# A change to a kernel

A Trainium2 kernel in raw Bass. Each change is traced through the code before it is run; then its result is given, and at the end why.

## The inputs

From the reference program:

~~~python
kernel_name = 'mk_decoder_postln_d4_seqx_r4_60b82e'
~~~

The reference program's inputs, by name, type and shape:

~~~text
x: float32 [8, 100, 256]
ctx_1024: float32 [8, 361, 256]
mask_SxS_bc0: bool [100, 100]
mask_Bx1xSxS2_ik0: int32 [8, 1, 100, 361]
L0_attn_Wq: float32 [256, 256]
L0_attn_Wk: float32 [256, 256]
L0_attn_Wv: float32 [256, 256]
L0_attn_Wo: float32 [256, 256]
L0_xattn_Wq: float32 [256, 256]
L0_xattn_bq: float32 [256]
L0_xattn_Wk: float32 [256, 256]
L0_xattn_bk: float32 [256]
L0_xattn_Wv: float32 [256, 256]
L0_xattn_bv: float32 [256]
L0_xattn_Wp: float32 [256, 256]
L0_xattn_bp: float32 [256]
L0_ffn_weight: float32 [256, 256]
L0_ffn_ln_gamma: float32 [256]
L0_ffn_ln_beta: float32 [256]
L1_attn_w_in: float32 [1024, 256]
L1_attn_w_conv: float32 [512, 1, 4]
L1_attn_w_xproj: float32 [96, 512]
L1_attn_w_dt: float32 [512, 64]
L1_attn_b_dt: float32 [512]
L1_attn_A_log: float32 [512, 16]
L1_attn_D: float32 [512]
L1_attn_w_out: float32 [256, 512]
L1_xattn_Wq: float32 [256, 1024]
L1_xattn_bq: float32 [1024]
L1_xattn_Wk: float32 [256, 1024]
L1_xattn_bk: float32 [1024]
L1_xattn_Wv: float32 [256, 1024]
L1_xattn_bv: float32 [1024]
L1_xattn_Wo: float32 [1024, 256]
L1_xattn_bo: float32 [256]
L1_ffn_wq: float32 [256, 256]
L1_ffn_wk: float32 [256, 256]
L1_ffn_wv: float32 [256, 256]
L1_ffn_wp: float32 [256, 256]
L1_ffn_wo: float32 [256, 256]
L1_ffn_ln1_g: float32 [256]
L1_ffn_ln1_b: float32 [256]
L1_ffn_ln2_g: float32 [256]
L1_ffn_ln2_b: float32 [256]
L1_ffn_sel_w: float32 [256, 32]
L1_ffn_keys: float32 [32, 256, 128]
L1_ffn_values: float32 [32, 128, 256]
L2_attn_norm_w: float32 [256]
L2_attn_Wq: float32 [256, 256]
L2_attn_Wk: float32 [256, 256]
L2_attn_Wv: float32 [256, 256]
L2_attn_Wbeta: float32 [8, 256]
L2_attn_bbeta: float32 [8]
L2_attn_Wig: float32 [8, 256]
L2_attn_big: float32 [8]
L2_attn_Wog: float32 [8, 256]
L2_attn_bog: float32 [8]
L2_attn_Wout: float32 [256, 256]
L2_attn_bout: float32 [256]
L2_xattn_Wq: float32 [256, 256]
L2_xattn_Wk: float32 [256, 256]
L2_xattn_Wv: float32 [256, 256]
L2_xattn_hist_W: float32 [256, 512]
L2_xattn_hist_b: float32 [512]
L2_xattn_hist_ln_g: float32 [512]
L2_xattn_hist_ln_b: float32 [512]
L2_xattn_ctx_W1: float32 [512, 128]
L2_xattn_ctx_b1: float32 [128]
L2_xattn_ctx_W2: float32 [128, 1]
L2_xattn_ctx_b2: float32 [1]
L2_xattn_kg_W1: float32 [512, 256]
L2_xattn_kg_b1: float32 [256]
L2_xattn_kg_ln_g: float32 [256]
L2_xattn_kg_ln_b: float32 [256]
L2_xattn_kg_W2: float32 [256, 144]
L2_xattn_kg_b2: float32 [144]
L2_xattn_proj_W: float32 [256, 256]
L2_xattn_proj_b: float32 [256]
L2_ffn_gate_w: float32 [15, 256]
L2_ffn_fc1_w: float32 [15, 512, 256]
L2_ffn_fc1_b: float32 [15, 512]
L2_ffn_geglu_mult: float32 [15, 256]
L2_ffn_fc2_w: float32 [15, 256, 256]
L2_ffn_fc2_b: float32 [15, 256]
L2_ffn_s_fc1_w: float32 [1024, 256]
L2_ffn_s_fc1_b: float32 [1024]
L2_ffn_s_geglu_mult: float32 [512]
L2_ffn_s_fc2_w: float32 [256, 512]
L2_ffn_s_fc2_b: float32 [256]
L3_attn_wqk: float32 [256, 256]
L3_attn_wov: float32 [256, 256]
L3_xattn_W_q: float32 [256, 256]
L3_xattn_W_k: float32 [256, 256]
L3_xattn_W_v: float32 [256, 256]
L3_xattn_W_o: float32 [256, 256]
L3_ffn_g_shared: float32 [256]
L3_ffn_W1_s: float32 [2, 256, 1024]
L3_ffn_b1_s: float32 [2, 1024]
L3_ffn_W2_s: float32 [2, 1024, 256]
L3_ffn_b2_s: float32 [2, 256]
L3_ffn_g_routed: float32 [256]
L3_ffn_W1_r: float32 [8, 256, 1024]
L3_ffn_b1_r: float32 [8, 1024]
L3_ffn_W2_r: float32 [8, 1024, 256]
L3_ffn_b2_r: float32 [8, 256]
L3_ffn_centroids: float32 [256, 8]
~~~

## The kernel

This version passes the check below. Parts that the changes do not touch are left out, as marked.

~~~python
from collections import namedtuple
from contextlib import ExitStack, contextmanager
import numpy as np
import concourse.bass as bass
import concourse.mybir as mybir
F32 = mybir.dt.float32
F32R = mybir.dt.float32r
I32 = mybir.dt.int32
U8 = mybir.dt.uint8
ALU = mybir.AluOpType
ACT = mybir.ActivationFunctionType
AX = mybir.AxisListType
B, S, D = 8, 100, 256
KEYS = 361
P = 128
KT = D // P
TOK = B * S
KROWS = 121
# ... lines 19 to 71 left out
def norm_sum_vector(dve, st, s, y, x_b, bias, j=0):
    steps = 1 if bias is None else 2
    dve.wait_ge(s.y_ready, j + 1)
    dve.tensor_tensor(st.resid[:, j, :], y, x_b, ALU.add).then_inc(s.resid_ready, 1)
    if bias is not None:
        dve.wait_ge(s.resid_ready, j * steps + 1)
        dve.tensor_tensor(st.resid[:, j, :], st.resid[:, j, :], bias, ALU.add).then_inc(s.resid_ready, 1)
    dve.wait_ge(s.resid_ready, (j + 1) * steps)
    norm_stats_vector(dve, st, s, j)
def norm_stats_vector(dve, st, s, j=0):
# ... lines 82 to 84 left out
def normalise_vector(dve, st, s, j=0, gain=None, shift=None):
# ... lines 86 to 96 left out
def rstd_pool(pool, st, s, j=0, eps=1e-5):
# ... lines 98 to 101 left out
def store_pool(pool, st, s, x_b, j=0):
    pool.wait_ge(s.xnew_ready, j + 1)
    pool.tensor_copy(x_b, st.xnew[:, j, :]).then_inc(s.x_stored, 1)
def turn_tensor(pe, st, s, bank, j=0):
    pe.wait_ge(s.xnew_ready, j + 1)
    for k in range(KT):
        last = pe.transpose(st.ps[:, bank, k * S:(k + 1) * S], st.xnew[:, j, k * P:(k + 1) * P], st.ident[0:S, 0:S])
    last.then_inc(s.xnew_turned, 1)
def store_scalar(act, st, s, bank, xt_b, j=0):
    act.wait_ge(s.xnew_turned, j + 1)
    act.activation(xt_b, st.ps[:, bank, 0:KT * S].rearrange("p (k t) -> p k t", k=KT), ACT.Copy)
def all_batches(nc, ctx, st, name):
    def sb(n, shape):
        return ctx.enter_context(nc.sbuf_tensor(f"{name}_{n}", shape, F32))
    wide = State()
    wide.ps, wide.ident, wide.minus_half, wide.xnew = st.ps, st.ident, st.minus_half, st.X
# ... lines 118 to 128 left out
def attention(nc, st, name, heads, hd, cross, w, bias=None, plus_one=False, mask=None, mask_dram=None,
# ... lines 130 to 138 left out
    groups = heads // pg
    steps = groups * per_turn
# ... lines 141 to 171 left out
        for i, (kind, part) in enumerate(parts):
            table[-1 if j == 0 else (j - 1) * groups + i * (groups - 1) // len(parts)].append((kind, j, part))
    through = [x for n in sorted(table) for x in table[n] if x[0] not in ("o", "norm")]
    place = {x: c for c, x in enumerate(through)}
    side_bank = lambda x: 6 + place[x] % 2
    with ExitStack() as ctx:
        def sb(n, shape, dt=F32):
            return ctx.enter_context(nc.sbuf_tensor(f"{name}_{n}", shape, dt))
# ... lines 180 to 216 left out
        with turns_of(nc, B // per_turn) as turn, stage_sems(nc, sems + NORM_SEMS, looped=B > per_turn) as s, nc.Block(no_gpsimd_drain=True) as block:
# ... lines 218 to 245 left out
            def _(sp):
                for j in range(per_turn):
# ... lines 248 to 252 left out
                    if bd is not None:
                        if j >= 2:
                            sp.wait_ge(s.masked_ready, (j - 1) * groups)
# ... lines 256 to 258 left out
            def _(pool):
                def tokens(j):
                    if not whole:
                        pool.tensor_copy(xcur[:, j], xT[:, :, batch(j), :]).then_inc(s.xcur_ready, 1)
                    if cross and not whole:
                        pool.tensor_copy(ctx_cur[:, j], st.ctxT[:, batch(j), :, :]).then_inc(s.ctx_ready, 1)
# ... lines 265 to 324 left out
            def _(pe):
                def issue(x):
# ... lines 327 to 344 left out
                    elif kind == "v":
                        t, col = part
                        rows = min(krows, nk - t * krows)
# ... lines 348 to 422 left out
                for n in sorted(table):
# ... lines 424 to 429 left out
                    if conv and 0 <= n < steps - 1:
                        scores(n + 1)
                    if conv and 0 <= n - 2 < steps:
# ... lines 433 to 437 left out
            def _(act):
                def copy_out(x):
# ... lines 440 to 455 left out
                    elif kind == "v":
                        t, col = part
                        rows = min(krows, nk - t * krows)
                        step = act.activation(vals[0:rows, j % nv, t, col:col + vw], st.ps[0:rows, bank, 0:vw], ACT.Copy)
# ... lines 460 to 465 left out
                def first_taps(n):
                    j, g = divmod(n, groups)
# ... lines 468 to 476 left out
                def exponentials(n):
                    j, g = divmod(n, groups)
# ... lines 479 to 485 left out
                for n in sorted(table):
                    if conv and 0 <= n < steps:
                        first_taps(n)
                    if conv and 0 <= n - turn_lag < steps:
                        copy_probs(act, n - turn_lag)
                    if 0 <= n - lag < steps:
# ... lines 492 to 496 left out
            def _(dve):
                def copy_out(x):
# ... lines 499 to 508 left out
                    elif kind == "v":
                        t, col = part
                        rows = min(krows, nk - t * krows)
                        dve.tensor_tensor(vals[0:rows, j % nv, t, col:col + vw], st.ps[0:rows, bank, 0:vw], bias["v"][0:rows, col:col + vw],
# ... lines 513 to 520 left out
                def convolve(n):
                    j, g = divmod(n, groups)
# ... lines 523 to 541 left out
                def maxima(n):
                    j, g = divmod(n, groups)
# ... lines 544 to 547 left out
                    rows = score_tile(n)
                    if masked:
# ... lines 550 to 562 left out
                        dve.tensor_tensor(s_sb[:, n % 2], rows, m, ALU.add).then_inc(s.masked_ready, 1)
                        dve.wait_ge(s.masked_ready, n + 1)
                        rows = s_sb[:, n % 2]
                    dve.tensor_reduce(nmax[:, j, g * pg:(g + 1) * pg], rows, AX.X, ALU.max, negate=True).then_inc(s.max_ready, 1)
                def outputs(j):
# ... lines 568 to 574 left out
                    dve.wait_ge(s.values_done, (j + 1) * groups)
# ... lines 576 to 581 left out
                for n in sorted(table):
                    if conv and 0 <= n < steps:
                        mask_scores(n)
                    if not conv and 0 <= n < steps:
                        maxima(n)
                    if not conv and 0 <= n - turn_lag < steps:
                        copy_probs(dve, n - turn_lag)
                    if conv and 0 <= n - 1 < steps:
                        convolve(n - 1)
                    if conv and 0 <= n - lag < steps:
# ... lines 592 to 602 left out
def quad_attention(nc, st, name, w, bias=None, plus_one=False, rope=None, mask_dram=None):
    H, HD = 16, 16
    quads = B * QUADS
    T = 3
    rows = [min(KROWS, KEYS - t * KROWS) for t in range(T)]
    S_BANK, T_BANK, O_BANK, SIDE = 0, 4, 6, 7
    HALF = B // 2
    with ExitStack() as ctx:
        def sb(n, shape, dt=F32):
            return ctx.enter_context(nc.sbuf_tensor(f"{name}_{n}", shape, dt))
# ... lines 613 to 633 left out
        with stage_sems(nc, sems + NORM_SEMS) as s, nc.Block(no_gpsimd_drain=True) as block:
# ... lines 635 to 732 left out
            def _(pe):
                def project(x):
# ... lines 735 to 744 left out
                    elif kind == "k":
                        for k in range(KT):
                            last = pe.matmul(st.ps[:, bank, 0:KEYS], w.k[:, k, part * P:(part + 1) * P], st.ctxT[:, j, k, :],
                                             start=(k == 0), stop=(k == KT - 1))
                        last.then_inc(s.k_ready, 1)
                    else:
                        for k in range(KT):
                            last = pe.matmul(st.ps[0:rows[part], bank, 0:D], st.ctxT[:, j, k, part * KROWS:part * KROWS + rows[part]], w.v[:, k, :],
# ... lines 753 to 774 left out
                def scores(h):
                    n, a = divmod(h, 2)
                    j, u = divmod(n, QUADS)
                    m, par = divmod(u, 2)
# ... lines 779 to 796 left out
                def turn(h):
                    n, a = divmod(h, 2)
# ... lines 799 to 808 left out
                def values(n):
                    j, u = divmod(n, QUADS)
                    m, par = divmod(u, 2)
# ... lines 812 to 848 left out
            def _(act):
# ... lines 850 to 870 left out
                def exponentials(h):
                    n, a = divmod(h, 2)
# ... lines 873 to 886 left out
                def copy_turned(h):
                    n, a = divmod(h, 2)
# ... lines 889 to 905 left out
            def _(dve):
                def copy_out(x):
# ... lines 908 to 936 left out
                    elif kind == "v":
# ... lines 938 to 940 left out
                        n = rows[part]
# ... lines 942 to 955 left out
                def maxima(h):
                    n, a = divmod(h, 2)
# ... lines 958 to 976 left out
                def copy_turned(h):
                    n, a = divmod(h, 2)
# ... lines 979 to 1004 left out
                for h in range(last):
                    j, i = divmod(h, 2 * QUADS)
# ... lines 1007 to 1020 left out
def self_heads(nc, st, name, w, bias=None, mask=None, conv=None, xT=None, inner=None, between=None):
# ... lines 1022 to 1024 left out
    HALF = B // 2
    AHEAD, STAGED = 3, 3
    LOADED = B - 1
    xT = st.XT if xT is None else xT
    with ExitStack() as ctx:
        def sb(n, shape, dt=F32):
            return ctx.enter_context(nc.sbuf_tensor(f"{name}_{n}", shape, dt))
# ... lines 1032 to 1044 left out
        staged = sb("staged", [S, STAGED, H // 2, REL]) if between else None
# ... lines 1046 to 1053 left out
        with stage_sems(nc, sems + NORM_SEMS) as s, nc.Block(no_gpsimd_drain=True) as block:
# ... lines 1055 to 1092 left out
            staged_tile = lambda part, i: staged[:, part // 2 % STAGED, 4 * (part % 2) + 2 * i:4 * (part % 2) + 2 * i + 2, :].rearrange("q h r -> q (h r)")
            def wait_staged(eng, part):
                unit = part // 2
                if unit >= STAGED:
                    eng.wait_ge(bd_stored[unit % STAGED], 16 * (unit // STAGED))
            def load(sp, j):
                for unit in (2 * j, 2 * j + 1):
                    sp.wait_ge(bd_stored[unit % STAGED], 16 * (unit // STAGED + 1))
# ... lines 1101 to 1103 left out
            if between:
                @block.sync
                def _(sp):
                    for j in range(B):
                        if j >= AHEAD:
                            load(sp, j - 1)
                        for unit in (2 * j, 2 * j + 1):
                            sp.wait_ge(s.bd_first_copied, 2 * unit + 2)
                            sp.wait_ge(s.bd_second_copied, 2 * unit + 2)
                            sp.dma_start(between.rows(j)[:, (unit % 2) * (H // 2):(unit % 2 + 1) * (H // 2), :], staged[:, unit % STAGED]).then_inc(bd_stored[unit % STAGED], 16)
# ... lines 1114 to 1144 left out
            def _(pe):
# ... lines 1146 to 1175 left out
                def positions(part):
                    j, q = divmod(part, 4)
# ... lines 1178 to 1195 left out
                def scores(j):
# ... lines 1197 to 1207 left out
                    for n in range(G):
                        m, par = divmod(n, 2)
# ... lines 1210 to 1214 left out
                def convolve(g):
                    j, r = divmod(g, G)
# ... lines 1217 to 1235 left out
                def values(j):
# ... lines 1237 to 1241 left out
                    for n in range(G):
                        m, par = divmod(n, 2)
# ... lines 1244 to 1305 left out
            def _(act):
# ... lines 1307 to 1326 left out
                def exponentials(g):
                    j, r = divmod(g, G)
# ... lines 1329 to 1336 left out
                def copy_turned(g):
                    j, r = divmod(g, G)
# ... lines 1339 to 1383 left out
            def _(dve):
# ... lines 1385 to 1401 left out
                def keep(g):
                    j, r = divmod(g, G)
# ... lines 1404 to 1409 left out
                def maxima(g):
                    j, r = divmod(g, G)
# ... lines 1412 to 1427 left out
                def copy_turned(g):
                    j, r = divmod(g, G)
# ... lines 1430 to 1500 left out
def wide_heads(nc, st, name, w, bias):
    H, HD, PAIRS, T = 16, 64, 8, 3
    rows = [min(KROWS, KEYS - t * KROWS) for t in range(T)]
# ... lines 1504 to 1524 left out
    with ExitStack() as ctx:
        def sb(n, shape, dt=F32):
            return ctx.enter_context(nc.sbuf_tensor(f"{name}_{n}", shape, dt))
# ... lines 1528 to 1544 left out
        with stage_sems(nc, sems + NORM_SEMS) as s, nc.Block(no_gpsimd_drain=True) as block:
# ... lines 1546 to 1579 left out
            def _(pe):
                def on_the_side(x):
# ... lines 1582 to 1591 left out
                    elif kind == "v":
                        j, u = divmod(n, 2)
                        wide = rows[part] + 1
# ... lines 1595 to 1615 left out
                def scores(p):
                    j, m = divmod(p, PAIRS)
# ... lines 1618 to 1635 left out
                def values(p):
                    half, i = divmod(p, PER_HALF)
# ... lines 1638 to 1643 left out
                    for t in range(T):
                        for r in range(2):
                            last = pe.matmul(o_tile[HD * r:HD * (r + 1), i * S:(i + 1) * S], vals[0:rows[t], half % 2, t, i * P + r * HD:i * P + (r + 1) * HD],
                                             probsT[0:rows[t], p % 2, r, t * S:(t + 1) * S], start=(t == 0), stop=(t == T - 1), tile_position=(0, HD * r))
# ... lines 1648 to 1667 left out
            def _(act):
# ... lines 1669 to 1674 left out
                def exponentials(p):
                    j, m = divmod(p, PAIRS)
# ... lines 1677 to 1697 left out
                def cut_context(j):
                    if j >= 2:
                        act.wait_ge(s.v_ready, T * 2 * (j - 1))
                    act.activation(r(x_high[:, j % 2, :, 0:KEYS]), st.ctxT[:, j], ACT.Copy).then_inc(s.x_high_set, 1)
# ... lines 1702 to 1723 left out
            def _(dve):
                def copy_out(x):
# ... lines 1726 to 1735 left out
                    elif kind == "v":
# ... lines 1737 to 1739 left out
                        dve.tensor_copy(vals[0:rows[part], n % 2, part, :], st.ps[0:rows[part], bank, 0:VW]).then_inc(s.v_copied, 1)
# ... lines 1741 to 1764 left out
                def rest_of_context(j):
# ... lines 1766 to 1768 left out
                    dve.tensor_tensor(r(x_low[:, j % 2, :, 0:KEYS]), st.ctxT[:, j], x_high[:, j % 2, :, 0:KEYS], ALU.subtract).then_inc(s.x_low_set, 1)
# ... lines 1770 to 1793 left out
def l0_ffn(nc, st, dram):
# ... lines 1795 to 1797 left out
    with ExitStack() as ctx:
        def sb(n, shape, dt=F32):
            return ctx.enter_context(nc.sbuf_tensor(f"l0f_{n}", shape, dt))
# ... lines 1801 to 1898 left out
def l1_attn(nc, st, dram):
    DIN, NS, R, TAPS = 512, 16, 64, 4
    M = DIN // P
    HALF = TOK // 2
# ... lines 1903 to 1909 left out
    with ExitStack() as ctx:
        def sb(n, shape, dt=F32):
            return ctx.enter_context(nc.sbuf_tensor(f"l1a_{n}", shape, dt))
        hs = sb("hs", [P, M, TOK])
        gate = sb("gate", [P, M, TOK])
        xdbl = sb("xdbl", [R + 2 * NS, TOK])
        delta = sb("delta", [P, M, TOK])
        with ExitStack() as ctx2:
            def sb2(n, shape, dt=F32):
                return ctx2.enter_context(nc.sbuf_tensor(f"l1a_{n}", shape, dt))
            hpad = sb2("hpad", [P, M, B, pad + S])
            vraw, ev, lg = (sb2(n, [P, M, TOK]) for n in ("vraw", "ev", "lg"))
            er = sb2("er", [P, M, TOK])
            with stage_sems(nc, ["hpad_zero", "proj_ready", "hs_raw", "gate_done", "conv_step", "hs_done", "xdbl_ready",
# ... lines 1924 to 1932 left out
                def _(pe):
# ... lines 1934 to 1944 left out
                    for j in range(2):
                        for k in range(M):
                            last = pe.matmul(st.ps[0:R + 2 * NS, j, 0:HALF], w_xp[:, k, :], hs[:, k, j * HALF:(j + 1) * HALF],
# ... lines 1948 to 1950 left out
                    for m in range(M):
# ... lines 1952 to 1955 left out
                        for j in range(2):
                            last = pe.matmul(st.ps[:, 4 + 2 * (m % 2) + j, 0:HALF], st.w["m_dt"][0:R + 2 * NS, m * P:(m + 1) * P],
# ... lines 1958 to 1960 left out
                def _(act):
# ... lines 1962 to 1976 left out
                    act.activation(xdbl[:].rearrange("p (j t) -> p j t", j=2), st.ps[0:R + 2 * NS, 0:2, 0:HALF], ACT.Copy).then_inc(s.xdbl_done, 1)
# ... lines 1978 to 1990 left out
                @block.vector
                def _(dve):
                    for m in range(M):
                        dve.wait_ge(s.hs_raw, m + 1)
                        acc = hs[:, m, :].rearrange("p (b t) -> p b t", t=S)
                        dve.tensor_scalar(acc, hpad[:, m, :, 0:S], w_conv[:, m, 0:1], None, ALU.mult).then_inc(s.conv_step, 1)
                        for j in range(1, TAPS):
                            dve.wait_ge(s.conv_step, TAPS * m + j)
                            dve.scalar_tensor_tensor(acc, hpad[:, m, :, j:j + S], w_conv[:, m, j:j + 1], acc,
                                                     ALU.mult, ALU.add).then_inc(s.conv_step, 1)
                    for m in range(M):
                        rest = er[:, m, :]
                        dve.wait_ge(s.exp_done, m + 1)
                        dve.tensor_scalar(rest, ev[:, m, :], 1.0, 1.0, ALU.add, ALU.subtract).then_inc(s.sp_step, 1)
                        dve.wait_ge(s.sp_step, 3 * m + 1)
                        dve.tensor_tensor(rest, ev[:, m, :], rest, ALU.subtract).then_inc(s.sp_step, 1)
                        dve.wait_ge(s.sp_step, 3 * m + 2)
                        dve.wait_ge(s.v_done, m + 1)
                        dve.scalar_tensor_tensor(rest, vraw[:, m, :], 0.0, rest, ALU.max, ALU.add).then_inc(s.sp_step, 1)
                    for m in range(M):
                        dve.wait_ge(s.sp_step, 3 * m + 3)
                        dve.wait_ge(s.log_done, m + 1)
                        dve.tensor_tensor(delta[:, m, :], lg[:, m, :], er[:, m, :], ALU.add).then_inc(s.delta_done, 1)
        halves = lambda t: t[:].rearrange("p m (j t) -> p m j t", j=2)
        hs_h, gate_h, delta_h = halves(hs), halves(gate), halves(delta)
        rows_dram = nc.dram_tensor("l1a_rows_spilled", (2, NS, 2, HALF), F32).ap()
# ... lines 2017 to 2051 stand in the diff
                def _(sp):
                    for c in range(2):
                        sp.dma_start(rows_dram[:, :, c, :].rearrange("j i t -> i j t"),
                                     xdbl[R + c * NS:R + (c + 1) * NS, :].rearrange("i (j t) -> i j t", j=2)).then_inc(s.rows_stored, 16)
                    def store_key(u):
                        sp.wait_ge(s.key_copied, u + 1)
                        sp.dma_start(st.keys64[u], key_sb[:, u % STAGED, :]).then_inc(key_stored[u % STAGED], 16)
# ... lines 2059 to 2078 stand in the diff
                        pool.tensor_tensor(zc[:, n % DONE, :], z(n), rows[:, g % RING, 1, :], ALU.mult).then_inc(s.zc_pool, 1)
# ... lines 2080 to 2092 stand in the diff
                        if on_pool(n):
                            times_c(n)
                @block.scalar
                def _(act):
                    def copy_key(u):
                        if u == 0:
                            act.wait_ge(st.pack_loaded[4], 16)
                        if u >= STAGED:
                            act.wait_ge(key_stored[u % STAGED], 16 * (u // STAGED))
                        act.wait_ge(s.key_ready, u + 1)
                        act.activation(key_sb[:, u % STAGED, :], key_bank(u), ACT.Identity, bias=st.w["a4bk"][:, u % 8:u % 8 + 1]).then_inc(s.key_copied, 1)
                    for n in range(steps):
                        j, i, m, g = step(n)
                        if n >= 2:
                            act.wait_ge(s.scan_done, n - 1)
# ... lines 2108 to 2116 stand in the diff
                    def times_c(n):
                        j, i, m, g = step(n)
                        wait_rows(dve, g)
                        dve.wait_ge(s.scan_done, n + 1)
                        if n >= DONE:
                            dve.wait_ge(s.sum_done, n - DONE + 1)
# ... lines 2123 to 2129 stand in the diff
                        dve.tensor_tensor(tile, hs_h[:, m, j, :], tile, ALU.mult).then_inc(s.tile_done, 1)
                    for n in range(steps):
                        dve.wait_ge(s.da_reset, n + 1)
                        dve.wait_ge(s.dbx_ready, n + 1)
                        if on_pool(n):
                            if n >= 6:
                                dve.wait_ge(s.zc_pool, pool_before(n) - 1)
                        elif dve_before(n) >= 2:
                            dve.wait_ge(s.zc_dve, dve_before(n) - 1)
# ... lines 2139 to 2167 stand in the diff
            def _(pool):
                for j in range(B):
                    rstd_pool(pool, wide, s, j)
            @block.tensor
            def _(pe):
                for j in range(B):
                    for k in range(M):
                        last = pe.matmul(st.ps[0:S, j, 0:D], gate[:, k, j * S:(j + 1) * S], w_out[:, k, :], start=(k == 0), stop=(k == M - 1))
                    last.then_inc(s.y_ready, 1)
                for j in range(B):
                    turn_tensor(pe, wide, s, j, j)
            @block.scalar
            def _(act):
                for j in range(B):
                    store_scalar(act, wide, s, j, st.XT[:, :, j, :], j)
            @block.vector
            def _(dve):
                all_norms_vector(dve, wide, s, lambda j: norm_sum_vector(dve, wide, s, st.ps[0:S, j, 0:D], st.X[:, j, :], None, j))
GATE_SEMS = ["logits_ready", "score_ready", "score_step", "top_ready", "picked_ready", "left_ready", "gate_step",
             "gate_ready", "gate_turned", "gateT_stored", "first_loaded"]
class Gate:
    def __init__(self, nc, ctx, name, experts, top, ones_in_front, ones_behind, turns_per_gate=1):
        def sb(n, shape):
            return ctx.enter_context(nc.sbuf_tensor(f"{name}_{n}", shape, F32))
        self.experts, self.top, self.front = experts, top, ones_in_front
        self.marks = 8 - top
        self.width = ones_in_front + experts + ones_behind
# ... lines 2195 to 2242 left out
def experts(nc, st, name, kind, units, weights_in, gate, gate_row, inputs, b2, routed=None):
    HALF = TOK // 2
# ... lines 2245 to 2252 left out
    with ExitStack() as ctx:
        def sb(n, shape, dt=F32):
            return ctx.enter_context(nc.sbuf_tensor(f"{name}_{n}", shape, dt))
# ... lines 2256 to 2267 left out
        with stage_sems(nc, sems) as s, nc.Block(no_gpsimd_drain=True) as block:
# ... lines 2269 to 2301 left out
            def _(sp):
                def body(i, _):
                    for sl in sorted({sl for _, sl, _ in tiles_of(i)}):
# ... lines 2305 to 2313 left out
                        sp.dma_start(gates[sl][:], gate_rows[gate_row(i, sl)].partition_broadcast(P)).then_inc(gates_loaded[sl], 16)
# ... lines 2315 to 2456 left out
def experts_tail(nc, st, name, out=None):
# ... lines 2458 to 2492 left out
class Routes:
    SLOTS = 4
    def __init__(self, nc, ctx, st, name, experts, top, units, first_unit, unit_cols, constants, spare):
        def sb(n, shape, dt=F32):
            return ctx.enter_context(nc.sbuf_tensor(f"{name}_{n}", shape, dt))
# ... lines 2498 to 2501 left out
        self.steps = constants[0:S, 0:ROW_TILES]
        self.below = constants[0:S, ROW_TILES:ROW_TILES + E * E].rearrange("s (e f) -> s e f", e=E)
        self.numbers = constants[0:S, ROW_TILES + E * E:ROW_TILES + E * E + self.tiles]
        self.before, self.ones = sb("before", [S, S]), sb("ones", [S, S])
# ... lines 2506 to 2517 left out
        self.rows = nc.dram_tensor(f"{name}_rows", (self.tiles * P, D), F32).ap()
# ... lines 2519 to 2528 left out
    def sync_clear(self, sp, s):
        sp.wait_ge(s.constants_set, 1)
        src = self.zeros.unsqueeze(1).to_broadcast([P, self.tiles, D])
        sp.dma_start(self.rows.rearrange("(i p) d -> p i d", p=P), src).then_inc(self.cleared, 16)
    def tensor_rank(self, pe, st, s):
# ... lines 2534 to 2539 left out
        for b in range(B - 1):
            rest = [S, B - 1 - b, self.experts]
            last = pe.matmul(C[:, b + 1:B, :], self.ones[:], self.sel[:, b, :].unsqueeze(1).to_broadcast(rest), start=False, stop=(b == B - 2))
# ... lines 2543 to 2546 left out
    def vector_route(self, dve, st, s, gate):
# ... lines 2548 to 2550 left out
        dve.tensor_tensor(self.over[:], total.unsqueeze(2).to_broadcast([S, E, ROW_TILES]),
                          self.steps.unsqueeze(1).to_broadcast([S, E, ROW_TILES]), ALU.is_gt).then_inc(s.route_step, 1)
# ... lines 2553 to 2586 left out
    def pool_scatter(self, pool):
        pool.wait_ge(self.cleared, 16)
        for b in range(B):
            for k in range(self.top):
                pool.indirect_dma_start(self.rows, bass.IndirectOffsetOnAxis(self.row[:, b, k:k + 1], 0),
# ... lines 2592 to 2601 left out
def routed_experts(nc, st, routes, gain):
    N, R = routes.tiles, routes.SLOTS
# ... lines 2604 to 2607 left out
    with ExitStack() as ctx:
        def sb(n, shape, dt=F32):
            return ctx.enter_context(nc.sbuf_tensor(f"{name}_routed_{n}", shape, dt))
# ... lines 2611 to 2616 left out
        sems = [f"rows_loaded{i}" for i in range(ROW_SLOTS)] + ["x_turned", "x_cut", "x_split", "w1_cut", "w1_split", "w2_cut", "w2_split",
                "h_ready", "gelu_done", "h_cut", "h_split", "second_done", "y_copied"]
        with stage_sems(nc, sems) as s, nc.Block(no_gpsimd_drain=True) as block:
            rows_loaded = [s.rows_loaded0, s.rows_loaded1, s.rows_loaded2, s.rows_loaded3, s.rows_loaded4, s.rows_loaded5]
# ... lines 2621 to 2624 left out
            y_bank = lambda i: st.ps[:, 2 + i % 2, 0:D]
# ... lines 2626 to 2631 left out
            def _(sp):
                def load_rows(i):
                    after(sp, s.x_turned, i - ROW_SLOTS + 1)
                    sp.dma_start(x_rows[:, i % ROW_SLOTS, :], routes.rows[i * P:(i + 1) * P, :]).then_inc(rows_loaded[i % ROW_SLOTS], 16)
# ... lines 2636 to 2653 left out
            def _(pe):
                def turn_rows(i):
                    pe.wait_ge(rows_loaded[i % ROW_SLOTS], 16 * (i // ROW_SLOTS + 1))
# ... lines 2657 to 2674 left out
                def second(u):
# ... lines 2676 to 2680 left out
                    for j in range(4):
                        hi, lo = r(h_high[u % 2][:, j, :]), r(h_low[u % 2][:, j, :])
                        pe.matmul(y_bank(i), hi, r(w2(w_low, u, j)), start=(h == 0 and j == 0), stop=False)
                        pe.matmul(y_bank(i), hi, r(w2(w_high, u, j)), start=False, stop=False)
                        last = pe.matmul(y_bank(i), lo, r(w2(w_high, u, j)), start=False, stop=(h == 1 and j == 3))
# ... lines 2686 to 2721 left out
            def _(dve):
# ... lines 2723 to 2735 left out
                def copy_results(i):
                    dve.wait_ge(s.second_done, 2 * (i + 1))
                    after(dve, routes.stored[i % 2], 16 * (i // 2))
                    dve.tensor_copy(y_rows[i % 2][:], y_bank(i)).then_inc(s.y_copied, 1)
# ... lines 2740 to 2758 left out
def routed_tail(nc, st, routes, out=None):
# ... lines 2760 to 2819 left out
        st.yT = sb("yT", [P, KT, TOK])
# ... lines 2821 to 2865 left out
def l3_ffn(nc, st, dram):
    E, TOP, EPS = 8, 2, float(np.finfo(np.float32).eps)
    with ExitStack() as ctx:
        sb = lambda n, shape: ctx.enter_context(nc.sbuf_tensor(f"l3f_{n}", shape, F32))
        st.yT = sb("yT", [P, KT, TOK])
# ... lines 2871 to 2873 left out
        routes = Routes(nc, ctx, st, "l3f", E, TOP, dram["l3_ffn_units"], 8, KT * 2 * P + 2 * D + 2, st.w["f11route"], st.ctxT[:].rearrange("p b k n -> p (b k n)"))
        xn = routes.xn
        with ExitStack() as ctx2:
            sb2 = lambda n, shape: ctx2.enter_context(nc.sbuf_tensor(f"l3f_{n}", shape, F32))
            ss, ms, rrms = sb2("ss", [S, B]), sb2("ms", [S, B]), sb2("rrms", [S, B])
# ... lines 2879 to 2939 left out
def l1_ffn(nc, st, dram):
# ... lines 2941 to 2945 left out
    with ExitStack() as ctx:
        sb = lambda n, shape: ctx.enter_context(nc.sbuf_tensor(f"l1f_{n}", shape, F32))
        x2T = sb("xT", [P, KT, B, S])
        with ExitStack() as ctx2:
            sb2 = lambda n, shape: ctx2.enter_context(nc.sbuf_tensor(f"l1f_{n}", shape, F32))
            pT = sb2("pT", [P, KT, REL])
# ... lines 2952 to 2987 left out
            self_heads(nc, st, "l1f", weights(st, "f5"), xT=x2T, inner=InnerNorm(st.w["f5g2"][0:S, :], st.w["f5s2"][0:S, :], x2T),
                       between=Between(pT=pT, rows=position_rows, skewed=skewed))
        st.yT = sb("yT", [P, KT, TOK])
# ... lines 2991 to 3016 left out
def l2_attn(nc, st, dram):
# ... lines 3018 to 3026 left out
    with ExitStack() as ctx:
        def sb(n, shape):
            return ctx.enter_context(nc.sbuf_tensor(f"l2a_{n}", shape, F32))
# ... lines 3030 to 3179 left out
def l2_xattn(nc, st, dram):
    H, C, TAPS, NT, EPS = 16, 512, 9, 3, 1e-5
# ... lines 3182 to 3189 left out
    with ExitStack() as ctx:
        sb = lambda n, shape, dt=F32: ctx.enter_context(nc.sbuf_tensor(f"l2x_{n}", shape, dt))
        keep, mask_add = sb("keep", [S, S]), sb("mask_add", [S, S])
        with ExitStack() as ctx2:
            sb2 = lambda n, shape: ctx2.enter_context(nc.sbuf_tensor(f"l2x_{n}", shape, F32))
            KEPT = 6
            eh, sq = sb2("eh", [P, KEPT, CT, KEYS]), sb2("sq", [P, 2, CT, KEYS])
            sq_sum, g1T, aw = sb2("sq_sum", [P, 2, KEYS]), sb2("g1T", [P, 2, KEYS]), sb2("aw", [P, 4, KEYS])
            hvar, hrstd, rstd_wide = sb2("hvar", [KROWS, 2, NT]), sb2("hrstd", [KROWS, 2, NT]), sb2("rstd_wide", [KROWS, 2, NT, P])
            awmax, awsum, awinv, ccT = sb2("awmax", [P, B]), sb2("awsum", [P, B]), sb2("awinv", [P, B]), sb2("ccT", [P, CT, B])
            w_mean, b_sum, b_centred = sb2("w_mean", [P, KT]), sb2("b_sum", [P, 1]), sb2("b_centred", [P, CT])
            w2_wide, ones = sb2("w2_wide", [P, P]), sb2("ones", [P, P])
            ZERO_ROWS = 100
            zeros = sb2("zeros", [ZERO_ROWS, B * LINE // ZERO_ROWS])
# ... lines 3204 to 3209 left out
            with stage_sems(nc, sems) as s, nc.Block(no_gpsimd_drain=True) as block:
# ... lines 3211 to 3241 left out
                def _(pe):
                    def project(n):
                        for c in range(CT):
                            if n >= 1:
                                pe.wait_ge(s.eh_copied, CT * (n - 1) + c + 1)
                            for k in range(KT):
                                last = pe.matmul(st.ps[:, c, 0:KEYS], w_hist[:, k, c * P:(c + 1) * P], st.ctxT[:, n, k, :], start=(k == 0), stop=(k == KT - 1))
# ... lines 3249 to 3390 left out
            kp, kpT, kern8 = sb2("kp", [B, D]), sb2("kpT", [P, KT, B]), sb2("kern8", [B, H, TAPS])
            kstats, kmv, kvar, krstd = sb2("kstats", [B, 6]), sb2("kmv", [B, 2]), sb2("kvar", [B, 1]), sb2("krstd", [B, 1])
            kmax, ksum = sb2("kmax", [B, H]), sb2("ksum", [B, H])
            net_rows = sb2("net_rows", [B, 3 * D + W2])
# ... lines 3395 to 3397 left out
            sems = ["k1_ready", "kp_step", "kvar_done", "krstd_done", "kp_normed", "kp_done", "kp_turned", "kpT_done", "k2_ready", "kern_step",
                    "kern_exp", "kern8_done", "taps_stored", "mask_loaded", "rows_loaded", "keep_done"]
            with stage_sems(nc, sems) as s, nc.Block(no_gpsimd_drain=True) as block:
                @block.sync
                def _(sp):
                    sp.dma_start(net_rows[:], dram["kernel_net_rows"]).then_inc(s.rows_loaded, 16)
# ... lines 3404 to 3435 left out
                def _(dve):
                    dve.wait_ge(s.rows_loaded, 16)
# ... lines 3438 to 3507 left out
def rows_on_partitions(*parts):
    rows = np.concatenate(parts)
    return np.concatenate([rows, np.zeros((P - len(rows), rows.shape[1]), rows.dtype)])
# ... lines 3511 to 3522 left out
    mult = np.concatenate([a["L2_ffn_geglu_mult"], np.stack([sm[:f], sm[f:]])])
# ... lines 3524 to 3537 left out
def pack_plan():
    T = lambda n: (lambda a: k_major(a[n].T))
# ... lines 3540 to 3601 left out
def program(nc, dram, out, stages):
    plan = pack_plan()
    st = State()
    with ExitStack() as ctx:
        def sb(n, shape, dt=F32):
            return ctx.enter_context(nc.sbuf_tensor(n, shape, dt))
        st.X = sb("X", [S, B, D])
        st.XT = sb("XT", [P, KT, B, S])
        st.ctxT = sb("ctxT", [P, B, KT, KEYS])
        st.ps = ctx.enter_context(nc.psum_tensor("ps", [P, 8, BANK], F32))
        st.resid, st.xnew = sb("resid", [S, TURN, D]), sb("xnew", [S, TURN, D])
        st.stats, st.meanvar = sb("stats", [S, TURN, 6]), sb("meanvar", [S, TURN, 2])
        st.vareps, st.rstd = sb("vareps", [S, TURN]), sb("rstd", [S, TURN])
        st.minus_half = sb("minus_half", [P, 1])
        st.tables = sb("tables_sb", [P, sum(n for _, n in TABLES)])
        ends = np.cumsum([n for _, n in TABLES])
        st.ident, st.causal, st.causal_high, heads16, heads64, st.quarter16, st.minus_quarter16 = (st.tables[:, int(end) - n:int(end)] for (_, n), end in zip(TABLES, ends))
        st.head_mask = {16: heads16, 64: heads64}
        st.w = {}
# ... lines 3621 to 3633 left out
        pack_loaded = {i: ctx.enter_context(nc.semaphore(f"pack{i}_loaded")) for i in packs}
        st.routing = [ctx.enter_context(nc.semaphore(f"routing{i}")) for i in range(4 + Routes.SLOTS)]
        st.x_out, st.out = ctx.enter_context(nc.semaphore("x_out")), out
        st.pack_loaded = pack_loaded
        st.keys64 = nc.dram_tensor("l1x_keys", (8 * B, P, KEYS), F32).ap()
        SETS.append(SemaphoreSets(nc))
        with nc.Block(no_gpsimd_drain=True) as block:
            @block.sync
            def _(sp):
                sp.dma_start(packs[stages[0]], dram[f"pack{stages[0]}"]).then_inc(pack_loaded[stages[0]], 16)
# ... lines 3644 to 3650 left out
        for n, i in enumerate(stages):
            if n == 0:
                nc.sync.dma_start(st.ctxT[:], dram["ctx_features"]).then_inc(ctx_loaded, 16)
            if n + 1 < len(stages):
                nxt = stages[n + 1]
                nc.sync.dma_start(packs[nxt], dram[f"pack{nxt}"]).then_inc(pack_loaded[nxt], 16)
            for eng in (nc.tensor, nc.vector, nc.scalar, nc.gpsimd):
                eng.wait_ge(pack_loaded[i], 16)
# ... lines 3659 to 3706 left out
~~~

## The check

Each version is built for the chip and then run in the instruction-level simulator with its race detector on. The run must end, and the outputs must be finite and agree with the reference within bounds. A version can fail by a data race, a semaphore race, a deadlock, NaN or inf, wrong values, a read of memory that it has not written, or a refusal by the build. The simulator fills memory that was never written with NaN and refuses most reads of bytes that still belong to an earlier tile. The race detector takes semaphore waits and drains, with what follows from them, as order. Queue order serves between TensorE's matmuls and transposes, except in the row-tile case below; on another engine it does not order a compute instruction's write after an earlier compute instruction's read, whatever the distance. It also counts as data races, when nothing orders them, two engines on one PSUM bank and 32-partition quadrant, reads included; two matmuls from different row tiles of one tiling mode into one bank and quadrant; and two Pool instructions in which different Q7 cores both read or both write the same 16 partitions, the cores being counted from each operand's start partition. A wait on an engine's compute instruction covers its earlier compute instructions. Most reads of SBUF or PSUM bytes last written under another tensor's name are refused, padding included.

## Change 1, to the kernel above

~~~diff
--- before.py
+++ after.py
@@ -2017,35 +2017,38 @@
         with ExitStack() as ctx2:
             def sb2(n, shape):
                 return ctx2.enter_context(nc.sbuf_tensor(f"l1a_{n}", shape, F32))
-            BUFS, RING = 4, 4
+            BUFS, RING = 4, 6
             rows = sb2("rows", [P, RING, 2, HALF])
             DONE = 8
             dbx, zc = sb2("dbx", [P, BUFS, HALF]), sb2("zc", [P, DONE, HALF])
-            z_dve, z_pool = sb2("z_dve", [P, 2, HALF]), sb2("z_pool", [P, 2, HALF])
-            KEY_TILES, STAGED, KEY_LAG = 8 * B, 3, 6
+            z_pool = sb2("z_pool", [P, 2, HALF])
+            KEY_TILES, KEYS_AHEAD, STAGED, KEY_LAG = 8 * B, 6, 3, 5
             key_sb = sb2("key_sb", [P, STAGED, KEYS])
             w_key = st.w["a4k"].rearrange("p (k n) -> p k n", k=KT)
-            key_bank = lambda u: st.ps[:, 6 + u % 2, 0:KEYS]
-            dx = sb2("dx", [P, 2, M, HALF])
-            per_half = M * NS
-            steps = 2 * per_half
-            groups = 2 * NS
-            y_bank = lambda m: st.ps[:, m, 0:HALF]
+            key_bank = lambda u: st.ps[:, 2 + u % 2, 0:KEYS]
+            dx = sb2("dx", [P, 4, HALF])
+            per_pair = 2 * NS
+            steps = 2 * M * NS
+            groups = steps // 2
+            FINISH_LAG = 3
+            y_bank = lambda m: st.ps[:, m % 2, 0:HALF]
+            key_halves = lambda n: 2 * KEYS_AHEAD + n * 2 * (KEY_TILES - KEYS_AHEAD) // steps
+            keys_copied = lambda n: KEYS_AHEAD if n <= KEY_LAG else key_halves(n - KEY_LAG) // 2
             da = lambda n: st.ps[:, 4 + n % 2, 0:HALF]
             on_pool = lambda n: n % 3 == 2
             pool_before = lambda n: n // 3
             dve_before = lambda n: n - pool_before(n)
-            z = lambda n: z_pool[:, pool_before(n) % 2, :] if on_pool(n) else z_dve[:, dve_before(n) % 2, :]
+            z = lambda n: z_pool[:, pool_before(n) % 2, :] if on_pool(n) else st.ps[:, 6 + dve_before(n) % 2, 0:HALF]
             row_sems = [f"rows_loaded{r}" for r in range(RING)]
             with stage_sems(nc, ["rows_stored", "dx_ready", "da_ready", "da_reset", "dbx_ready", "scan_done",
                                  "zc_dve", "zc_pool", "sum_done", "skip_done", "tile_done", "key_ready", "key_copied",
                                  "key_stored0", "key_stored1", "key_stored2"] + row_sems) as s, nc.Block(no_gpsimd_drain=True) as block:
-                rows_loaded = [s.rows_loaded0, s.rows_loaded1, s.rows_loaded2, s.rows_loaded3]
+                rows_loaded = [s.rows_loaded0, s.rows_loaded1, s.rows_loaded2, s.rows_loaded3, s.rows_loaded4, s.rows_loaded5]
                 key_stored = [s.key_stored0, s.key_stored1, s.key_stored2]
                 def step(n):
-                    j, rest = divmod(n, per_half)
-                    i, m = divmod(rest, M)
-                    return j, i, m, n // M
+                    pair, rest = divmod(n, per_pair)
+                    i, part = divmod(rest, 2)
+                    return pair // 2, i, pair % 2 * 2 + part, n // 2
                 def wait_rows(eng, g):
                     eng.wait_ge(rows_loaded[g % RING], 16 * (g // RING + 1))
                 @block.sync
@@ -2059,20 +2062,23 @@
                     sp.wait_ge(s.rows_stored, 32)
                     for g in range(groups):
                         if g >= RING:
-                            sp.wait_ge(s.zc_dve, dve_before((g - RING + 1) * M))
-                            sp.wait_ge(s.zc_pool, pool_before((g - RING + 1) * M))
-                        sp.dma_start(rows[:, g % RING], rows_dram[g // NS, g % NS].partition_broadcast(P)).then_inc(rows_loaded[g % RING], 16)
+                            sp.wait_ge(s.zc_dve, dve_before((g - RING + 1) * 2))
+                            sp.wait_ge(s.zc_pool, pool_before((g - RING + 1) * 2))
+                        sp.dma_start(rows[:, g % RING], rows_dram[g // (2 * NS), g % NS].partition_broadcast(P)).then_inc(rows_loaded[g % RING], 16)
+                        if g == RING - 1:
+                            for u in range(KEYS_AHEAD):
+                                store_key(u)
                         if g >= RING:
-                            store_key(2 * (g - RING))
-                            store_key(2 * (g - RING) + 1)
-                    for u in range(2 * (groups - RING), KEY_TILES):
+                            for u in range(keys_copied(2 * (g - RING)), keys_copied(2 * (g - RING + 1))):
+                                store_key(u)
+                    for u in range(keys_copied(2 * (groups - RING)), KEY_TILES):
                         store_key(u)
                     for r in range(STAGED):
                         sp.wait_ge(key_stored[r], 16 * len(range(r, KEY_TILES, STAGED)))
                 @block.gpsimd
                 def _(pool):
                     def times_c(n):
-                        g = n // M
+                        g = n // 2
                         pool.wait_ge(s.scan_done, n + 1)
                         if n >= DONE:
                             pool.wait_ge(s.sum_done, n - DONE + 1)
@@ -2080,13 +2086,13 @@
                     for n in range(steps):
                         j, i, m, g = step(n)
                         if i == 0:
-                            pool.tensor_tensor(dx[:, j, m, :], delta_h[:, m, j, :], hs_h[:, m, j, :], ALU.mult).then_inc(s.dx_ready, 1)
+                            pool.tensor_tensor(dx[:, m, :], delta_h[:, m, j, :], hs_h[:, m, j, :], ALU.mult).then_inc(s.dx_ready, 1)
                             pool.wait_ge(s.dx_ready, j * M + m + 1)
-                        if m == 0:
+                        if m % 2 == 0:
                             wait_rows(pool, g)
                         if n >= BUFS:
                             pool.wait_ge(s.scan_done, n - BUFS + 1)
-                        pool.tensor_tensor(dbx[:, n % BUFS, :], dx[:, j, m, :], rows[:, g % RING, 0, :], ALU.mult).then_inc(s.dbx_ready, 1)
+                        pool.tensor_tensor(dbx[:, n % BUFS, :], dx[:, m, :], rows[:, g % RING, 0, :], ALU.mult).then_inc(s.dbx_ready, 1)
                         if n >= 3 and on_pool(n - 3):
                             times_c(n - 3)
                     for n in range(steps - 3, steps):
@@ -2108,9 +2114,12 @@
                         act.activation(da(n), delta_h[:, m, j, :], ACT.Exp, scale=a_log[:, m, i:i + 1]).then_inc(s.da_ready, 1)
                         act.wait_ge(s.da_ready, n + 1)
                         act.mul(st.ps[:, 4 + n % 2, 0:HALF:S], st.ps[:, 4 + n % 2, 0:HALF:S], 0.0).then_inc(s.da_reset, 1)
-                        if n >= KEY_LAG and n % 2 == 0:
-                            copy_key((n - KEY_LAG) // 2)
-                    for u in range((steps - KEY_LAG) // 2, KEY_TILES):
+                        if n == 1:
+                            for u in range(KEYS_AHEAD):
+                                copy_key(u)
+                        for u in range(keys_copied(n), keys_copied(n + 1)):
+                            copy_key(u)
+                    for u in range(keys_copied(steps), KEY_TILES):
                         copy_key(u)
                 @block.vector
                 def _(dve):
@@ -2123,7 +2132,7 @@
                         dve.tensor_tensor(zc[:, n % DONE, :], z(n), rows[:, g % RING, 1, :], ALU.mult).then_inc(s.zc_dve, 1)
                     def finish(j, m):
                         tile = gate_h[:, m, j, :]
-                        dve.wait_ge(s.sum_done, (j + 1) * per_half - M + m + 1)
+                        dve.wait_ge(s.sum_done, (2 * j + m // 2 + 1) * per_pair - 1 + m % 2)
                         dve.scalar_tensor_tensor(hs_h[:, m, j, :], hs_h[:, m, j, :], st.w["m_d"][:, m:m + 1], y_bank(m),
                                                  ALU.mult, ALU.add).then_inc(s.skip_done, 1)
                         dve.wait_ge(s.skip_done, j * M + m + 1)
@@ -2139,29 +2148,34 @@
                         dve.tensor_tensor_scan(z(n), da(n), dbx[:, n % BUFS, :], 0.0, ALU.mult, ALU.add).then_inc(s.scan_done, 1)
                         if n >= 1 and not on_pool(n - 1):
                             times_c(n - 1)
-                        if per_half + 2 <= n < per_half + 2 + M:
-                            finish(0, n - per_half - 2)
+                        pair, part = divmod(n - FINISH_LAG, per_pair)
+                        if pair >= 1 and part < 2:
+                            finish((pair - 1) // 2, (pair - 1) % 2 * 2 + part)
                     if not on_pool(steps - 1):
                         times_c(steps - 1)
-                    for m in range(M):
+                    for m in (2, 3):
                         finish(1, m)
                 @block.tensor
                 def _(pe):
+                    def key_half(v):
+                        u, k = divmod(v, 2)
+                        b, pair = divmod(u, 8)
+                        if k == 0 and u >= 2:
+                            pe.wait_ge(s.key_copied, u - 1)
+                        last = pe.matmul(key_bank(u), w_key[:, k, pair * P:(pair + 1) * P], st.ctxT[:, b, k, :], start=(k == 0), stop=(k == KT - 1))
+                        if k == KT - 1:
+                            last.then_inc(s.key_ready, 1)
+                    pe.wait_ge(st.pack_loaded[4], 16)
+                    for v in range(2 * KEYS_AHEAD):
+                        key_half(v)
                     for n in range(steps):
                         j, i, m, g = step(n)
                         pe.wait_ge(*((s.zc_pool, pool_before(n) + 1) if on_pool(n) else (s.zc_dve, dve_before(n) + 1)))
-                        if j == 1 and i == 0:
-                            pe.wait_ge(s.skip_done, m + 1)
+                        if i == 0 and n >= per_pair:
+                            pe.wait_ge(s.skip_done, j * M + m - 1)
                         pe.matmul(y_bank(m), st.ident, zc[:, n % DONE, :], start=(i == 0), stop=(i == NS - 1)).then_inc(s.sum_done, 1)
-                        u, k = divmod(n, 2)
-                        b, pair = divmod(u, 8)
-                        if n == 0:
-                            pe.wait_ge(st.pack_loaded[4], 16)
-                        if k == 0 and u >= 2:
-                            pe.wait_ge(s.key_copied, u - 1)
-                        part = pe.matmul(key_bank(u), w_key[:, k, pair * P:(pair + 1) * P], st.ctxT[:, b, k, :], start=(k == 0), stop=(k == KT - 1))
-                        if k == KT - 1:
-                            part.then_inc(s.key_ready, 1)
+                        for v in range(key_halves(n), key_halves(n + 1)):
+                            key_half(v)
         wide = all_batches(nc, ctx, st, "l1a")
         with stage_sems(nc, NORM_SEMS) as s, nc.Block(no_gpsimd_drain=True) as block:
             @block.gpsimd
~~~

### Trace

1. The hunks in order.
   - Setup hunk: `RING` goes 4 to 6. `z_dve` leaves SBUF, and DVE's `z` moves to PSUM banks 6 and 7. Key banks move to 2 and 3, `y_bank` to 0 and 1. `dx` becomes `[P, 4, HALF]`. The step order becomes pairs of m. Two `rows_loaded` semaphores are added.
   - sync: row reuse waits, the DRAM index, and the key store schedule.
   - gpsimd: `g = n // 2`, `dx` index, row wait on even m.
   - scalar: key copies are rescheduled.
   - vector: the `finish` threshold and its place.
   - tensor: `key_half`, six keys ahead, the new `skip_done` wait.

2. Indices. HALF=400, M=4, NS=16, so `steps`=128, `per_pair`=32, `groups`=64. n=0 gives (j0,i0,m0,g0); n=33 gives pair 1, j0, i0, m3, g16; n=64 gives pair 2, j1, m0, g32; n=127 gives j1, i15, m3, g63. `rows_dram[g // (2 * NS), g % NS]` gives (0,0), (0,0), (1,0) and (1,15) for g=0, 16, 32, 63, matching j and i. Every (j,i,m) occurs once.

3. Space. `rows` grows 2*2*400*4=6400 B, `dx` shrinks 6400 B, and `z_dve` saves 3200 B. The total falls.

4. Operands. The scan reads da from PSUM, dbx from SBUF, and now writes fp32 `z` to PSUM or `z_pool`. The Trainium skill (PSUM) permits VectorE one PSUM tensor input and 4-byte writes. `times_c` on DVE reads z from PSUM and rows from SBUF: one PSUM input again. The Pool version takes only n%3==2, whose z is `z_pool` in SBUF, so GpSimd never meets PSUM. All outputs are 400 or 361 fp32 columns, inside a bank.

5. Does reuse of banks 6 and 7 race? Scan with DVE index d writes slot d%2 and waits `zc_dve` >= d-1, which covers `times_c` of index d-2, its last reader. For n=3, d=2: wait 1. Only DVE touches 6 and 7 here. `times_c` waits `scan_done` n+1 before reading. Closed.

6. Row ring. DMA g=6 writes slot 0 after `zc_dve` >= `dve_before(2)`=2 and `zc_pool` >= 0: steps 0 and 1, all of group 0. g=63 waits for steps below 116, that is, group 57 and earlier. The `dbx` read of half 0 is covered too, since zc follows scan and scan follows `dbx_ready`. The zero wait is satisfied at once. The wait values 16*(g//6+1) go with slots g%6, and the next increment on a slot comes only after its readers. At least one step in each group is a DVE step, and it waits for the row before zc.

7. `dx` now has one slot per m. Pool writes dx[0] at n=64 after its own read at n=30; queue order would not serve as order. At n=63 Pool has waited `scan_done` >= 60, and scan 30 itself waited `dbx_ready` >= 31, so the read is finished. m=1: n=65 against 31; m=2: 96 against 62; m=3: 97 against 63; the same waits close each. `dx_ready` thresholds run 1,2,3,4,...,8 because first visits go m0,m1,m2,m3 in each j.

8. y banks. Pair p leaves part 0 finished at matmul n=32p+30 and part 1 at 32p+31. `finish` waits (p+1)*32-1+m%2: for (0,0) 31, for (0,1) 32, for (1,3) 128. These are exact. PE at n=32 has m=2 and waits `skip_done` >= 1; n=33 waits 2; n=64 (j1,m0) waits 3; n=97 waits 6. Each is precisely the finish that read that bank. So DVE reads bank 0 while PE may write bank 1, never the same bank. `start=(i == 0)` clears only its own bank, and keys are in 2 and 3.

9. `finish` calls: n=35,36 give (0,0),(0,1); 67,68 give (0,2),(0,3); 99,100 give (1,0),(1,1); the tail gives (1,2),(1,3). Eight calls in `skip_done` order. The early overwrite of `hs_h` follows Pool's i=0 read of the same slice through `dx_ready`, `dbx_ready` and the scans.

10. Can PE and DVE lock at n=32? PE stops until DVE passes scan 35 and finish. Scan 35 needs da 35 and dbx 35; `times_c(34)` needs `sum_done` 27. Finish needs `sum_done` 31, whose matmul 30 needs zc up to 30, already issued. `times_c(40)` needs 33, after the release. Nothing closes a cycle, provided ACT is not held by keys, which comes next.

11. Key counts. `key_halves(n)`=12+n*116//128; at 128 it is 128=2*64. Halves 0 to 11 are issued ahead and the rest in the loop, each once. `keys_copied` stays 6 through n=5 and reaches key_halves(123)//2=123//2=61 at 128; the ACT tail copies 61 to 63. SP stores 0 to 5 at g=5, then contiguous ranges to `keys_copied(116)`, then the tail.

12. Start-up. PE key 2 waits `key_copied` 1; ACT copies 0 to 5 after da(1), which needs no scan by the printed `n >= 2` guard. Copy 3 waits store 0, which SP issues after rows 0 to 5, and those need no zc. All proceed. Rows 6 are first needed at n=12, after these stores.

13. Middle trip. At ACT step n a copied key has its halves below key_halves(n-4), so PE issued it by step n-5. PE n-5 needs zc n-5: DVE issues that after scan n-4, Pool after dbx n-2, which waits scan n-5. Neither needs da(n+1). For DVE step 35, ACT step 34 asks for PE step 29, ahead of the skip wait at 32.
    PE step p starting key u waits for the copy of u-2. Those halves end two before key u's first, so ACT does that copy by about step p+3. That ACT step needs PE no later than p-2, so no circle.

14. ACT against SP. Copy u waits for the store of u-3, copied at least six steps earlier because halves advance at most one per step. SP reaches that store after rows g with 2(g-5) <= n-4, so it needs only zc below n-4. Those values use rows already loaded and PE steps well behind. No circle. At the end the row waits ahead of the stores of 58 to 60 need zc through 115 only.

15. Key banks and staging. PE writes bank 2+u%2 after `key_copied` u-1, meaning u-2 is read. ACT reads the other bank meanwhile. `key_sb` slot u%3 is rewritten after 16*(u//3) on its own semaphore. The `pack_loaded[4]` wait now heads the PE queue, before its first `w_key` read. Pool's first dx product has no wait on the previous block's DVE, so the passing code already depends on the block boundary; the early PE writes to bank 2 rest on the same boundary.

16. Unseen: `SemaphoreSets` capacity for two more names (22 instead of 20), whose lines are left out; nothing printed limits it.

17. Nothing found breaks. The riskiest new access is PE's reuse of `y_bank(m)` for the next pair while DVE reads it; `pe.wait_ge(s.skip_done, j * M + m - 1)` closes it with exact counts. The second risk, a cycle among key copies, stores and rows, closes in steps 13 and 14. The forecast is a pass.

Verdict before the run: it passes the check (chance of passing: 88 in 100).

### Result

The version passed the check.

## Why change 1 passed

A near version failed with a data race:

~~~text
RaceCondition: Single-core race (core 0)
WRITE(l1a_rows) without proper synchronization with prior op READ(l1a_rows) which is Pool instruction #98, but this WRITE is only synchronized with Pool instructions through #94. The current op is SDMA packets on HWDGE queue of SP (qSPDynamicHW) engines 0,1,2,3,4,5,6,7,8,9,10,11,12,13,14,15 (#23 on engine 0).
Prior Instruction I-4984 :  PL TensorTensor wait:S[scan_done]>=3 out=[dt.float32@l1a_zc_set+800:[[3200, 128], [1, 400]]] in=[dt.float32@l1a_z_pool_set:[[800, 128], [1, 400]], dt.float32@l1a_rows_set+400:[[4800, 128], [1, 400]]] op=AluOpType.mult  update:S[zc_pool]++1
[cut]
~~~

From that version to this one:

~~~diff
--- before.py
+++ after.py
@@ -2079,5 +2079,5 @@
                 def _(pool):
                     def times_c(n):
-                        g = n // M
+                        g = n // 2
                         pool.wait_ge(s.scan_done, n + 1)
                         if n >= DONE:
~~~

The version is easiest to break in the row ring, because a group now spans two steps instead of M = 4. The sync engine refills slot `g % RING` after `dve_before((g - RING + 1) * 2)` and `pool_before((g - RING + 1) * 2)`. For g = 6 that is `zc_dve` >= 2 and `zc_pool` >= 0, which covers steps 0 and 1, the only readers of group 0. The count holds only if every reader uses two steps per group. In Pool's `times_c` the line `g = n // 2` does so: step 2 reads group 1, slot 1, and g = 7 waits for `zc_pool` >= 1.

The near version kept `g = n // M`. Its prior read waits `scan_done` >= 3, so n = 2, and takes `l1a_rows_set+400` with a row of 4800 elements: slot 0, second half. The correct group is 1. A `zc_pool` wait of 0 cannot cover that read, and the message says the write is synchronized only through Pool #94, not #98. The writer is likely the g = 6 DMA; the message does not give g. The rule, from the check and the message, is that a DMA overwrite must be ordered, by semaphore waits and drains with what follows from them, after every earlier compute instruction's read. The old index would also pick the wrong row for the product.

On a chip. No chip run of this version is shown, and a pass in the simulator leaves that open.

The trace in hindsight. The forecast was right. Step 6 decided it: "steps 0 and 1, all of group 0" recounts correctly. It did not run Pool's `times_c` index by hand, though step 1 listed `g = n // 2`.

Step 13 has two slips. "dbx n-2, which waits scan n-5": that wait is `scan_done` >= n-5, so scan n-6; scan n-5 is awaited by `times_c(n-5)` itself. "Those halves end two before key u's first": the last half of u-2 is 2u-3, three before 2u, so the copy comes by ACT step p+2 and needs PE p-3. The conclusion stands. Step 14's "at least six steps earlier" does not hold for copies 3 to 5, made in the same ACT step as 0 to 2, nor for the tail copies 62 and 63; step 12 and the last sentence of step 14 cover those cases. Step 4's "All outputs are 400 or 361 fp32 columns" leaves out `act.mul`, which writes four strided columns, also inside its bank.

Step 16 left the semaphore capacity open, on left-out lines, and step 15 leaned on a block boundary; the pass settles both for the simulator.

To carry over. When a change alters how many steps share a ring slot, recompute the slot index in every reader on every engine, and compare the highest step reading each slot with the refill's wait counts.
